# A change to a kernel

A Trainium2 kernel in raw Bass. Each change is traced through the code before it is run; then its result is given, and at the end why.

## The inputs

From the reference program:

~~~python
kernel_name = 'mk_gnn_resnorm_d2_gnn_r8_0d7f06'
~~~

The reference program's inputs, by name, type and shape:

~~~text
x: float32 [12500, 128]
src: int32 [212500]
dst: int32 [212500]
edge_attr_128: float32 [212500, 128]
L0_gnn_WQ: float32 [128, 128]
L0_gnn_WK: float32 [128, 128]
L0_gnn_WV: float32 [128, 128]
L0_gnn_WE: float32 [128, 128]
L0_gnn_bn_gamma: float32 [128]
L0_gnn_bn_beta: float32 [128]
L1_gnn_W: float32 [128, 128]
L1_gnn_att_src: float32 [128]
L1_gnn_att_dst: float32 [128]
L1_gnn_bias_gat: float32 [128]
L1_gnn_W1: float32 [128, 128]
L1_gnn_b1: float32 [128]
L1_gnn_g1: float32 [128]
L1_gnn_be1: float32 [128]
L1_gnn_W2: float32 [128, 128]
L1_gnn_b2: float32 [128]
L1_gnn_g2: float32 [128]
L1_gnn_be2: float32 [128]
~~~

## The kernel

This version passes the check below. Parts that the changes do not touch are left out, as marked.

~~~python
from contextlib import ExitStack
import concourse.bass as bass
from concourse import mybir
F32 = mybir.dt.float32
I32 = mybir.dt.int32
ALU = mybir.AluOpType
ACT = mybir.ActivationFunctionType
AX = mybir.AxisListType.X
P = 128
D = 128
H = 8
DH = D // H
# ... lines 13 to 18 left out
CE = 512
K = CE // P
U, V = 8, 16
B = 8
STAGES = 3
NC = -(-(-(-E // CE)) // V) * V
# ... lines 25 to 29 left out
LAST = E - (NC - 1) * CE
# ... lines 31 to 37 left out
LEAD = 2
# ... lines 39 to 41 left out
ROW0 = 2 * D + H
# ... lines 43 to 48 left out
    def __init__(self, eng, sem, start=0):
        self.eng, self.sem, self.start, self.n = eng, sem, start, 0
# ... lines 51 to 56 left out
def lead(eng, sems, by):
    for sem in sems:
        eng.sem_inc(sem, by)
# ... lines 60 to 108 left out
def row(ap, i):
    entry = ap[bass.ds(i, 1)]
    return entry.rearrange("a p k d -> p (a k) d") if len(ap.shape) == 4 else entry.rearrange("a p k -> p (a k)")
def before(i, slot, each, slots):
    return (i - slot) * (each // slots)
def landed(i, slot, each, slots):
    return before(i, slot, each, slots) + each
def build(nc, xt, xk, src_cols, dst_rows, dst_cols, edges, weights, vectors, out):
    with ExitStack() as ctx:
        def sb(name, shape, dt=F32):
            return ctx.enter_context(nc.sbuf_tensor(name, shape, dt))
        def dram(name, shape, dt=F32):
            return nc.dram_tensor(name, shape, dt, kind="Internal").ap()
        m = {}
        m["q_table"] = dram("q_table", [NP, D])
        m["kv_table"] = dram("kv_table", [NP, 2 * D])
        m["xl_table"] = dram("xl_table", [NP, ROW1])
        m["ad_row"] = dram("ad_row", [NP])
        m["x1t_table"] = dram("x1t_table", [P, NP])
        m["den_rows"] = dram("den_rows", [H, NP])
        m["inv_rows"] = dram("inv_rows", [H, NP])
        m["den_row1"] = dram("den_row1", [NP])
        m["inv_row1"] = dram("inv_row1", [NP])
        m["local_table"] = dram("local_table", [NC, CE])
        m["base_table"] = dram("base_table", [NC], I32)
        m["far_table"] = dram("far_table", [NC], I32)
        m["acc"] = sb("acc", [P, 2, NP])
        m["dst_local"] = sb("dst_local", [P, NC, K])
        m["base_row"] = sb("base_row", [P, NC + 1], I32)
        m["w"] = sb("w", [P, 7, D])
        m["vec"] = sb("vec", [P, 11])
        m["ident"] = sb("ident", [P, P])
        m["iota"] = sb("iota", [P, W])
        m["shifts"] = sb("shifts", [P, SHIFTS])
        m["used"] = []
        m["passed"] = ctx.enter_context(nc.semaphore("passed"))
        m["rows_in"] = [ctx.enter_context(nc.semaphore(f"rows_in{i}")) for i in range(V)]
        m["power"] = sb("power", [P, T])
        edges0(nc, m, xk, src_cols, dst_rows, dst_cols, edges, weights, vectors)
        far_windows0(nc, m, src_cols, edges)
        m["third"] = sb("third", [P, NP])
        nodes0(nc, m, xt)
        edges1(nc, m, src_cols)
        far_windows1(nc, m, src_cols)
        nodes1(nc, m, out)
def edges0(nc, m, xk, src_cols, dst_rows, dst_cols, edges, weights, vectors):
    with ExitStack() as ctx:
        sem = lambda name: counted(nc, ctx, m, name)
        sb = lambda name, shape, dt=F32: ctx.enter_context(nc.sbuf_tensor(name, shape, dt))
        ps = lambda name, shape: ctx.enter_context(nc.psum_tensor(name, shape, F32))
        acc = m["acc"]
        weights_in, rows_in, cols_in = sem("weights_in"), sem("rows_in"), sem("cols_in")
        xk_in = [sem(f"xk_in{piece}") for piece in range(len(XK_PIECES))]
        base_ready, base_stored, base_back = sem("base_ready"), sem("base_stored"), sem("base_back")
        ident_zero, made, step, scratch_free = sem("ident_zero"), sem("made"), sem("pro_step"), sem("scratch_free")
        projected, taken = sem("projected"), sem("taken")
        kv_stored = [sem(f"kv_stored{s}") for s in range(STAGES)]
        q_stored = [sem(f"q_stored{s}") for s in range(2)]
        rows = acc[0:CR, 0, 0:CJ * CE].rearrange("p (j e) -> p j e", e=CE)
        low = acc[0:CR, 0, CJ * CE:2 * CJ * CE].rearrange("p (j e) -> p j e", e=CE)
        rows_i = acc[0:CR, 0, 2 * CJ * CE:3 * CJ * CE].bitcast(I32).rearrange("p (j e) -> p j e", e=CE)
        cols_i = acc[:, 0, 3 * CJ * CE:3 * CJ * CE + NC * K].bitcast(I32).rearrange("p (c k) -> p c k", k=K)
        nodes_x = acc[:, 1, :].rearrange("p (g k q) -> p g k q", k=T, q=P)
        base_f = sb("base_f", [P, CJ])
        base_i = sb("base_i", [P, CJ], I32)
        far_f = sb("far_f", [P, CJ])
        far_i = sb("far_i", [P, CJ], I32)
        base_all_i = sb("base_all_i", [P, NC], I32)
        base_all = sb("base_all", [P, NC])
        far_row = sb("far_row", [P, NC + 1])
        kv_out = sb("kv_out", [P, STAGES, T, 2 * D])
        q_out = sb("q_out", [P, 2, T, D])
        kv_rows = m["kv_table"].rearrange("(g p k) d -> g p (k d)", k=T, p=P)
        q_rows = m["q_table"].rearrange("(g p k) d -> g p (k d)", k=T, p=P)
        src_in = [sem(f"src_in{i}") for i in range(2)]
        edge_in = [sem(f"edge_in{u}") for u in range(4)]
        window_in = [sem(f"window_in{u}") for u in range(4)]
        kv_in = m["rows_in"][0:U]
        local_in = [sem(f"local_in{u}") for u in range(4)]
        local_ready, local_stored, line_made = sem("local_ready"), sem("local_stored"), sem("line_made")
# ... lines 189 to 195 stand in the diff
        qw = sb("qw", [W, 4, D])
        local = sb("local", [W, 4, CE])
        line = sb("line", [P, 1])
        kv = sb("kv_g", [P, U, K, ROW0])
        hot = sb("hot", [P, 4, K, W])
        hott = sb("hott", [W, 2, CE])
        prod = sb("prod", [P, CE])
        score = sb("score", [P, 2, K * H])
        sums = sb("sums", [W, 2, D + H])
        ps_pair = ps("ps_pair", [P, 2, 2, CE])
# ... lines 206 to 212 stand in the diff
        @block.sync
        def _(sp):
            sp.dma_start(rows_i, dst_rows.rearrange("(p j) e -> p j e", j=CJ)).then_inc(rows_in, 16)
            sp.dma_start(cols_i, dst_cols).then_inc(cols_in, 16)
            def load_src(first, i):
                sp.dma_start(idx[:, i], src_cols[:, bass.ds(first, B * K)]).then_inc(src_in[i], 16)
            def load_edges(c, u):
                sp.dma_start(eat[:, u % 4], edges[bass.ds(c, 1)].rearrange("a d e -> d (a e)")).then_inc(edge_in[u % 4], 16)
            bases = base_registers(sp, regs, V, "sp0_base")
            def load_window(u, j):
                base = known_base(nc, sp, bases[j])
                sp.dma_start(qw[:, u % 4], m["q_table"][bass.ds(base, W), :]).then_inc(window_in[u % 4], 16)
            def load_local(c, u):
                sp.dma_start(local[:, u % 4], m["local_table"][bass.ds(c, 1), :].partition_broadcast(W)).then_inc(local_in[u % 4], 16)
            load_src(0, 0)
            load_src(B * K, 1)
            sp.wait_ge(base_ready, 1)
            sp.dma_start(m["base_table"].rearrange("(p j) -> p j", j=CJ), base_i[0:CR, :]).then_inc(base_stored, 16)
            sp.dma_start(m["far_table"].rearrange("(p j) -> p j", j=CJ), far_i[0:CR, :]).then_inc(base_stored, 16)
            def store_kv(g):
                sp.wait_ge(taken, 2 * g + 2)
                sp.dma_start(kv_rows[g], kv_out[:, g % STAGES].rearrange("p k d -> p (k d)")).then_inc(kv_stored[g % STAGES], 16)
            sp.wait_ge(local_ready, 1)
            sp.dma_start(m["local_table"].rearrange("(p j) e -> p j e", j=CJ), low).then_inc(local_stored, 16)
            for g in range(6):
                store_kv(g)
            sp.wait_ge(base_stored, 32)
            sp.dma_start(m["base_row"][0:1, 0:NC], m["base_table"].unsqueeze(0)).then_inc(base_back, 16)
            sp.dma_start(m["base_row"][FAR_ROW:FAR_ROW + 1, 0:NC], m["far_table"].unsqueeze(0)).then_inc(base_back, 16)
            sp.dma_start(base_all_i[:], m["base_table"].partition_broadcast(P)).then_inc(base_back, 16)
            for g in range(6, NG):
                store_kv(g)
            sp.wait_ge(local_stored, 16)
            for u in range(4):
                load_local(u, u)
                load_edges(u, u)
            for g in range(NG):
                sp.wait_ge(taken, 2 * NG + g + 1)
                sp.dma_start(q_rows[g], q_out[:, g % 2].rearrange("p k d -> p (k d)")).then_inc(q_stored[g % 2], 16)
            sp.wait_ge(base_back, 48)
            for s in range(2):
                sp.wait_ge(q_stored[s], 16 * ((NG + 1 - s) // 2))
            load_bases(sp, m, bases[0:4], 0)
            for u in range(4):
                load_window(u, u)
            def body(c, v, peeled):
                if v == 0:
                    load_bases(sp, m, bases[0:V - 4] if peeled else bases, c + 4)
                sp.wait_ge(spread, c + 1 + LEAD)
                if not (peeled and c + 4 >= NC):
                    load_local(c + 4, v)
                    load_edges(c + 4, v)
                    load_window(v, v)
                if v % B == 5 and not (peeled and c + 11 >= NC):
                    sp.wait_ge(kv_in[7], landed(c, v % U, 16 * K, U))
                    load_src((c - v) * K + (v // B + 2) * (B * K), v // B)
            over_chunks(sp, body, NC, V)
        @block.gpsimd
        def _(pool):
            nc.gpsimd.memset(m["ident"][:], 0.0).then_inc(ident_zero, 1)
            pool.wait_ge(ident_zero, 1)
            nc.gpsimd.affine_select(out=m["ident"][:], in_=m["ident"][:], compare_op=ALU.not_equal, fill=1.0,
                                    base=0, pattern=[[-1, P]], channel_multiplier=1).then_inc(made, 1)
            nc.gpsimd.iota(m["iota"][:], pattern=[[1, W]], base=0, channel_multiplier=0,
                           allow_small_or_imprecise_dtypes=True).then_inc(made, 1)
            nc.gpsimd.iota(m["shifts"][:], pattern=[[W, SHIFTS]], base=0, channel_multiplier=0,
                           allow_small_or_imprecise_dtypes=True).then_inc(made, 1)
            nc.gpsimd.memset(m["power"][:], -0.5).then_inc(made, 1)
            nc.gpsimd.iota(line[:], pattern=[[0, 1]], base=0, channel_multiplier=1,
                           allow_small_or_imprecise_dtypes=True).then_inc(made, 1)
            pool.wait_ge(scratch_free, 1)
            pool.wait_ge(local_stored, 16)
            nc.gpsimd.memset(acc[:, 0], 0.0).then_inc(clear, 1)
            def gather(c, v, last=False):
                u, i = v % U, v // B
                if u == 0:
                    pool.wait_ge(src_in[i], landed(c, v, 16, V))
                alone(pool, m["passed"])
                for k in range(-(-LAST // P) if last else K):
                    nc.gpsimd.indirect_dma_start(
                        out=kv[:, u, k, 0:2 * D], out_offset=None, in_=m["kv_table"],
                        in_offset=bass.IndirectOffsetOnAxis(ap=idx[:, i, u * K + k:u * K + k + 1],
                                                            axis=0)).then_inc(kv_in[u], 16)
            for s in range(STAGES):
                pool.wait_ge(kv_stored[s], 16 * (-(-(NG - s) // STAGES)))
            for u in range(U):
                gather(u, u)
            def body(c, v, peeled):
                pool.wait_ge(summed, c + 1 + LEAD)
                gather(c + U, (v + U) % V, peeled and c + U == NC - 1)
            over_chunks(pool, body, NC - U, V)
            pool.wait_ge(made, 5)
            pool.wait_ge(clear, 1)
        @block.tensor
        def _(pe):
            lead(pe, [spread, summed, turned], LEAD)
            wkv = m["w"][:, WK:WV + 1, :].rearrange("p a d -> p (a d)")
            pe.wait_ge(weights_in, 32)
            for g in range(NG):
                for piece, (first, end) in enumerate(XK_PIECES):
                    if g == first:
                        pe.wait_ge(xk_in[piece], 16)
                if g >= 2:
                    pe.wait_ge(taken, 2 * g - 2)
                for k in range(T):
                    mm = nc.tensor.matmul(ps_pair[:, g % 2, k // 2, at(k % 2, 2 * D)], nodes_x[:, g, k], wkv, start=True, stop=True)
                    if k % 2 == 1:
                        mm.then_inc(projected, 1)
            for g in range(NG):
                pe.wait_ge(taken, 2 * NG - 2 + g // 2 * 2 if g < 4 else 2 * NG + g - 3)
                for k in range(T):
                    mm = nc.tensor.matmul(ps_pair[:, 1 - g % 4 // 2, g % 2, at(k, D)], nodes_x[:, g, k], m["w"][:, WQ], start=True, stop=True)
                mm.then_inc(projected, 1)
            pe.wait_ge(made, 5)
            pe.wait_ge(taken, 3 * NG)
            def spread_out(c, u, first=False):
                b = u % 2
                pe.wait_ge(edge_in[u % 4], landed(c, u % 4, 16, 4))
                if not first:
                    pe.wait_ge(gated, c - 1 + LEAD)
                for k in range(K):
                    nc.tensor.matmul(ps_eh[:, b, k], eat[:, u % 4, at(k, P)], m["w"][:, WE], start=True, stop=True)
                pe.wait_ge(window_in[u % 4], landed(c, u % 4, 16, 4))
                pe.wait_ge(hott_ready, c + 1)
                for k in range(K):
                    mm = nc.tensor.matmul(ps_q[:, b, k], hott[:, b, at(k, P)], qw[:, u % 4], start=True, stop=True)
                mm.then_inc(spread, 1)
            def sum_up(c, u):
# ... lines 341 to 346 stand in the diff
                                          start=(k == 0), stop=(k == K - 1))
                mm.then_inc(summed, 1)
# ... lines 349 to 355 stand in the diff
                                 start=True, stop=True).then_inc(turned, 1)
            spread_out(0, 0, True)
            spread_out(1, 1, True)
            def body(c, u, peeled):
                sum_up(c, u)
                if not (peeled and c + 2 >= NC):
                    spread_out(c + 2, (u + 2) % U)
                turn_sums(c, u)
            over_chunks(pe, body, NC, U)
        @block.scalar
        def _(act):
            act.dma_start(m["w"][:], weights).then_inc(weights_in, 16)
# ... lines 368 to 374 stand in the diff
                for half in range(2):
                    act.wait_ge(projected, 2 * g + half + 1)
                    nc.scalar.activation(kv_out[:, g % STAGES, 2 * half:2 * half + 2].rearrange("p k d -> p (k d)"),
                                         ps_pair[:, g % 2, half], ACT.Identity).then_inc(taken, 1)
            for g in range(NG):
                if g >= 2:
                    act.wait_ge(q_stored[g % 2], 16 * (g // 2))
                act.wait_ge(projected, 2 * NG + g + 1)
                nc.scalar.activation(q_out[:, g % 2].rearrange("p k d -> p (k d)"), ps_pair[:, 1 - g % 4 // 2, g % 2],
                                     ACT.Identity, scale=DH ** -0.5).then_inc(taken, 1)
            def keep_sums(c, u):
                b = u % 2
                act.wait_ge(summed, c + 1 + LEAD)
                act.wait_ge(turned, c - 1 + LEAD)
# ... lines 389 to 396 stand in the diff
                if not (peeled and c + 1 >= NC):
                    weigh(c + 1, (u + 1) % U)
            over_chunks(act, body, NC, U)
        @block.vector
        def _(dve):
            do = Steps(dve, step).ordered
            dve.wait_ge(rows_in, 16)
            do(nc.vector.tensor_copy(rows, rows_i))
            do(nc.vector.tensor_scalar(low, rows, 0.0, FAR, ALU.is_lt, ALU.mult))
            do(nc.vector.tensor_tensor(low, low, rows, ALU.add))
            do(nc.vector.tensor_reduce(base_f[0:CR, :], low, AX, ALU.min))
            do(nc.vector.tensor_reduce(far_f[0:CR, :], rows, AX, ALU.max))
            do(nc.vector.tensor_copy(base_i[0:CR, :], base_f[0:CR, :]))
            do(nc.vector.tensor_tensor(far_f[0:CR, :], far_f[0:CR, :], base_f[0:CR, :], ALU.subtract))
            nc.vector.tensor_copy(far_i[0:CR, :], far_f[0:CR, :]).then_inc(base_ready, 1)
            dve.wait_ge(base_ready, 1)
            nc.vector.tensor_tensor(low, rows, base_f[0:CR, :].unsqueeze(2).to_broadcast([CR, CJ, CE]),
                                    ALU.subtract).then_inc(local_ready, 1)
            dve.wait_ge(cols_in, 16)
            do(nc.vector.tensor_copy(m["dst_local"][:], cols_i))
            dve.sem_inc(scratch_free, 1)
            dve.wait_ge(base_back, 48)
            do(nc.vector.tensor_copy(base_all[:], base_all_i[:]))
            do(nc.vector.tensor_tensor(m["dst_local"][:], m["dst_local"][:],
                                       base_all[:].unsqueeze(2).to_broadcast([P, NC, K]), ALU.subtract))
            reach = far_row[FAR_ROW:FAR_ROW + 1]
            do(nc.vector.tensor_copy(reach[:, 0:NC], m["base_row"][FAR_ROW:FAR_ROW + 1, 0:NC]))
            do(nc.vector.tensor_reduce(reach[:, NC:NC + 1], reach[:, 0:NC], AX, ALU.max))
            do(nc.vector.tensor_copy(m["base_row"][FAR_ROW:FAR_ROW + 1, NC:NC + 1], reach[:, NC:NC + 1]))
            dve.wait_ge(made, 5)
            do(nc.vector.memset(ps_turn[:, :, 0:2 * W], 0.0))
            do(nc.vector.tensor_copy(ps_iota, m["iota"][:]))
            lead(dve, [gated, added], LEAD)
            def one_hot(c, u):
                nc.vector.tensor_tensor(hot[:, u % 4],
                                        m["dst_local"][:, bass.ds(c, 1), :].rearrange("p a k -> p (a k)")
                                        .unsqueeze(2).to_broadcast([P, K, W]),
                                        ps_iota.unsqueeze(1).to_broadcast([P, K, W]),
                                        ALU.is_equal).then_inc(hot_ready, 1)
            def one_hot_turned(c, u):
                dve.wait_ge(local_in[u % 4], landed(c, u % 4, 16, 4))
                nc.vector.tensor_scalar(hott[:, u % 2], local[:, u % 4], line[0:W], None, ALU.is_equal).then_inc(hott_ready, 1)
            def attend(c, u):
                b = u % 2
                short = 16 * (K - -(-LAST // P)) if isinstance(c, int) and c == NC - 1 else 0
                flat = lambda v: v.rearrange("p k d -> p (k d)")
                dve.wait_ge(spread, c + 1 + LEAD)
                dve.wait_ge(kv_in[u], landed(c, u, 16 * K, U) - short)
                nc.vector.tensor_tensor(prod[:].rearrange("p (k d) -> p k d", d=D), ps_q[:, b],
                                        kv[:, u, :, 0:D], ALU.mult).then_inc(mult, 1)
# ... lines 447 to 452 stand in the diff
                nc.vector.tensor_scalar(score[:, b], score[:, b], CLIP, -CLIP, ALU.min, ALU.max).then_inc(scored, 1)
# ... lines 454 to 460 stand in the diff
                b = u % 2
                window = acc[:, 0:2, bass.ds(known_base(nc, dve, bases[u]), W)]
                dve.wait_ge(turned, c + 1 + LEAD)
                dve.wait_ge(added, c + LEAD)
                nc.vector.tensor_tensor(window, window, ps_turn[:, b, 0:2 * W].rearrange("p (a w) -> p a w", w=W),
                                        ALU.add).then_inc(added, 1)
            for c in range(3):
                one_hot(c, c)
            one_hot_turned(0, 0)
            one_hot_turned(1, 1)
            dve.wait_ge(projected, 3 * NG)
            nc.vector.memset(acc[:, 1], ATTN_EPS).then_inc(clear, 1)
            attend(0, 0)
            one_hot_turned(2, 2)
            value(0, 0)
            dve.wait_ge(clear, 2)
            def body(c, u, peeled):
                if u == 0:
                    load_bases(dve, m, bases, c)
                if not (peeled and c + 1 >= NC):
                    attend(c + 1, (u + 1) % U)
                if not (peeled and c + 3 >= NC):
                    one_hot(c + 3, (u + 3) % U)
                    one_hot_turned(c + 3, (u + 3) % U)
                if not (peeled and c + 1 >= NC):
                    value(c + 1, (u + 1) % U)
                add_up(c, u)
            over_chunks(dve, body, NC, U)
def far_windows0(nc, m, src_cols, edges):
    with ExitStack() as ctx:
        sem = lambda name: counted(nc, ctx, m, name)
        sb = lambda name, shape, dt=F32: ctx.enter_context(nc.sbuf_tensor(name, shape, dt))
        ps = lambda name, shape: ctx.enter_context(nc.psum_tensor(name, shape, F32))
        src_in, edge_in, kv_in = sem("far0_src_in"), sem("far0_edge_in"), sem("far0_kv_in")
        hot_ready, turned, copied = sem("far0_hot_ready"), sem("far0_turned"), sem("far0_copied")
        spread, scored, weighed = sem("far0_spread"), sem("far0_scored"), sem("far0_weighed")
        valued, summed, added, step = sem("far0_valued"), sem("far0_summed"), sem("far0_added"), sem("far0_step")
        idx = sb("far0_idx", [P, K], I32)
        eat = sb("far0_eat", [P, CE])
        qw = sb("far0_qw", [W, D])
        kv = sb("far0_kv", [P, K, 2 * D])
        nodes = sb("far0_nodes", [P, W])
        hot = sb("far0_hot", [P, K, W])
        hott = sb("far0_hott", [W, CE])
        prod, score, pex = sb("far0_prod", [P, K, D]), sb("far0_score", [P, K * H]), sb("far0_pex", [P, K, H])
        ps_hott = ps("far0_ps_hott", [P, CE])
        ps_eh, ps_q, ps_sum = ps("far0_ps_eh", [P, K, D]), ps("far0_ps_q", [P, K, D]), ps("far0_ps_sum", [P, CE])
        block = ctx.enter_context(nc.Block())
        @block.sync
        def _(sp):
            def body(c, j, visit):
                sp.dma_start(idx[:], src_cols[:, at(c, K)]).then_inc(src_in, 16)
                base = window_base(nc, sp, m, c, j)
                sp.dma_start(qw[:], m["q_table"][bass.ds(base, W), :]).then_inc(edge_in, 16)
                sp.dma_start(eat[:], edges[bass.ds(c, 1)].rearrange("a d e -> d (a e)")).then_inc(edge_in, 16)
                sp.wait_ge(added, visit * 2)
            over_far_windows(sp, m, body)
        @block.gpsimd
        def _(pool):
            def body(c, j, visit):
                pool.wait_ge(src_in, visit * 16)
                alone(pool, m["passed"])
                for k in range(K):
                    nc.gpsimd.indirect_dma_start(
                        out=kv[:, k], out_offset=None, in_=m["kv_table"],
                        in_offset=bass.IndirectOffsetOnAxis(ap=idx[:, k:k + 1], axis=0)).then_inc(kv_in, 16)
            over_far_windows(pool, m, body)
        @block.tensor
        def _(pe):
            def body(c, j, visit):
                pe.wait_ge(edge_in, visit * 32)
                pe.wait_ge(hot_ready, visit)
                alone(pe, m["passed"])
                for k in range(K):
                    mm = nc.tensor.transpose(ps_hott[0:W, at(k, P)], hot[:, k], m["ident"][:])
                mm.then_inc(turned, 1)
                pe.wait_ge(copied, visit)
                alone(pe, m["passed"])
                for k in range(K):
                    nc.tensor.matmul(ps_q[:, k], hott[:, at(k, P)], qw[:], start=True, stop=True)
# ... lines 541 to 543 left out
                pe.wait_ge(valued, visit)
                alone(pe, m["passed"])
                for k in range(K):
                    nc.tensor.matmul(ps_sum[:, 0:W], kv[:, k, D:2 * D], hot[:, k], start=(k == 0), stop=(k == K - 1))
                for k in range(K):
                    mm = nc.tensor.matmul(ps_sum[0:H, W:2 * W], pex[:, k], hot[:, k], start=(k == 0), stop=(k == K - 1))
                mm.then_inc(summed, 1)
            over_far_windows(pe, m, body)
        @block.scalar
        def _(act):
            def body(c, j, visit):
# ... lines 555 to 557 left out
                nc.scalar.activation(pex[:].rearrange("p k h -> p (k h)"), score[:], ACT.Exp).then_inc(weighed, 1)
            over_far_windows(act, m, body)
        @block.vector
        def _(dve):
            dve.sem_inc(step, 4)
            def body(c, j, visit):
                do = Steps(dve, step, visit * 4).ordered
                do(nc.vector.tensor_tensor(nodes[:], m["iota"][:], m["shifts"][:, bass.ds(j, 1)].to_broadcast([P, W]),
                                           ALU.add))
                nc.vector.tensor_tensor(hot[:], m["dst_local"][:, bass.ds(c, 1), :].rearrange("p a k -> p (a k)")
                                        .unsqueeze(2).to_broadcast([P, K, W]),
                                        nodes[:].unsqueeze(1).to_broadcast([P, K, W]),
# ... lines 570 to 572 left out
                do(nc.vector.tensor_tensor(prod[:], ps_q[:], kv[:, :, 0:D], ALU.mult))
                do(nc.vector.tensor_tensor(prod[:], prod[:], ps_eh[:], ALU.mult))
                do(nc.vector.tensor_reduce(score[:], prod[:].rearrange("p k (h d) -> p (k h) d", d=DH), AX, ALU.add))
                nc.vector.tensor_scalar(score[:], score[:], CLIP, -CLIP, ALU.min, ALU.max).then_inc(scored, 1)
                dve.wait_ge(weighed, visit)
                values = kv[:, :, D:2 * D].rearrange("p k (h d) -> p k h d", d=DH)
                nc.vector.tensor_tensor(values, values, pex[:].unsqueeze(3).to_broadcast([P, K, H, DH]),
                                        ALU.mult).then_inc(valued, 1)
                base = window_base(nc, dve, m, c, j)
                window, weights = m["acc"][:, 0, bass.ds(base, W)], m["acc"][0:H, 1, bass.ds(base, W)]
                dve.wait_ge(summed, visit)
                nc.vector.tensor_tensor(weights, weights, ps_sum[0:H, W:2 * W], ALU.add).then_inc(added, 1)
                nc.vector.tensor_tensor(window, window, ps_sum[:, 0:W], ALU.add).then_inc(added, 1)
                dve.wait_ge(added, visit * 2)
# ... lines 587 to 602 left out
def nodes0(nc, m, xt):
    with ExitStack() as ctx:
        sem = lambda name: counted(nc, ctx, m, name)
        sb = lambda name, shape, dt=F32: ctx.enter_context(nc.sbuf_tensor(name, shape, dt))
        ps = lambda name, shape: ctx.enter_context(nc.psum_tensor(name, shape, F32))
# ... lines 608 to 639 left out
        ps_y = ps("ps_y", [P, 2, T, D])
        ps_x1t = ps("ps_x1t", [P, G])
        ps_xl = ps("ps_xl", [P, T, 2 * D])
        ps_xlt = ps("ps_xlt", [P, G])
        ps_logit = ps("ps_logit", [P, G])
        ps_ad = ps("ps_ad", [P, G])
        table = m["xl_table"].rearrange("(g k p) d -> g p k d", k=T, p=P)
        block = ctx.enter_context(nc.Block())
        den = sb("den0", [P, H * NP // P])
        def inverse_back(eng, heads):
            for piece, (first, end) in enumerate(PIECES):
                for h in heads:
                    eng.dma_start(acc[h * DH:(h + 1) * DH, 1, first * G:end * G],
                                  m["inv_rows"][h, first * G:end * G].partition_broadcast(DH)).then_inc(inv_in[piece], 16)
        @block.sync
        def _(sp):
            sp.dma_start(m["den_rows"], acc[0:H, 1, :]).then_inc(den_out, 16)
# ... lines 657 to 659 left out
            sp.dma_start(den[:], m["den_rows"].rearrange("h (a n) -> (h a) n", a=P // H)).then_inc(den_in, 16)
            sp.wait_ge(inverted, 1)
            sp.dma_start(m["inv_rows"].rearrange("h (a n) -> (h a) n", a=P // H), den[:]).then_inc(inv_out, 16)
            sp.wait_ge(inv_out, 16)
            inverse_back(sp, range(0, H, 2))
            lead(sp, [*x1t_out, *row_out], DMA_LEAD)
            def body(g, s):
# ... lines 667 to 670 left out
                sp.dma_start(m["ad_row"][at(g, G)].unsqueeze(0), ad[:, s]).then_inc(row_out[s], 16)
# ... lines 672 to 692 left out
        def _(pe):
            lead(pe, [x1_turned], LEAD)
# ... lines 695 to 730 left out
        def _(act):
            lead(act, [row_ready], LEAD)
            act.wait_ge(inv_out, 16)
            inverse_back(act, range(1, H, 2))
# ... lines 735 to 769 left out
        def _(dve):
            lead(dve, [taken, y_ready, kept], LEAD)
# ... lines 772 to 780 left out
            for piece, (first, end) in enumerate(PIECES):
                dve.wait_ge(inv_in[piece], 16 * H)
# ... lines 783 to 800 left out
            do(nc.vector.tensor_tensor(wa_both[:], wa[:, 0:1].to_broadcast([P, P]), wa[:, 1:2].to_broadcast([P, P]), ALU.add))
# ... lines 802 to 837 left out
def edges1(nc, m, src_cols):
    with ExitStack() as ctx:
        sem = lambda name: ctx.enter_context(nc.semaphore(name))
        sb = lambda name, shape, dt=F32: ctx.enter_context(nc.sbuf_tensor(name, shape, dt))
        ps = lambda name, shape: ctx.enter_context(nc.psum_tensor(name, shape, F32))
# ... lines 843 to 849 left out
        weighed, summed, rescaled, added, set_up = sem("weighed1"), sem("summed1"), sem("rescaled"), sem("added1"), sem("set_up")
# ... lines 851 to 863 left out
        ps_lg = ps("ps_lg", [P, 4, G])
        lg, fade = ps_lg[:, :, 0:K * W].rearrange("p b (k w) -> p b k w", w=W), ps_lg[:, :, K * W:(K + 1) * W]
        ps_tops = ps("ps_tops", [P, 2, G])
        ps_top, ps_max = ps_tops[:, :, 0:P], ps_tops[:, :, P:P + W]
        ps_sum = ps("ps_sum1", [P, 2, CE // 2])
        ps_iota = ps("ps_iota1", [P, G])[:, 0:W]
# ... lines 870 to 898 left out
        def _(pool):
# ... lines 900 to 910 left out
            def body(c, u, peeled):
                pool.wait_ge(summed, c + 1 + LEAD)
# ... lines 913 to 915 left out
        def _(pe):
            lead(pe, [summed], LEAD)
# ... lines 918 to 921 left out
            def spread_max(c, u):
                pe.wait_ge(column, c + 1)
                nc.tensor.matmul(ps_max[:, u % 2, 0:W], col[:, u % 2:u % 2 + 1].to_broadcast([W, P]),
                                 m["ident"][0:W, 0:W], start=True, stop=True).then_inc(spread, 1)
            def sum_up(c, u):
# ... lines 927 to 930 left out
                nc.tensor.matmul(ps_sum[:, b, W:2 * W], ones, pws[:, b], start=True, stop=True).then_inc(summed, 1)
# ... lines 932 to 945 left out
        def _(act):
            lead(act, [weighed], LEAD)
            bases = base_registers(act, regs, V + 2, "act1_base")
            def weigh(c, u, j, first=False):
# ... lines 950 to 952 left out
                if not first:
                    act.wait_ge(summed, c - 1 + LEAD)
                nc.scalar.copy(third[:, bass.ds(base, W)], newm[:, b]).then_inc(max_written, 1)
                nc.scalar.activation(fade[:, u % 4], drop[:, b], ACT.Exp)
                nc.scalar.activation(pw[:, b], lg[:, u % 4], ACT.Exp).then_inc(weighed, 1)
            def logits(c, u, first=False):
                if not first:
                    act.wait_ge(weighed, c - 3 + LEAD)
# ... lines 961 to 981 left out
        def _(dve):
# ... lines 983 to 985 left out
            def find_off(c, u):
# ... lines 987 to 989 left out
                nc.vector.tensor_tensor(off[:], m["dst_local"][:, bass.ds(c, 1), :].rearrange("p a k -> p (a k)")
                                        .unsqueeze(2).to_broadcast([P, K, W]),
                                        ps_iota.unsqueeze(1).to_broadcast([P, K, W]),
# ... lines 993 to 1015 left out
            def shift(c, u, running):
# ... lines 1017 to 1019 left out
                nc.vector.tensor_tensor(lg[:, u % 4], lg[:, u % 4], newm[:, b].unsqueeze(1).to_broadcast([P, K, W]),
                                        ALU.subtract).then_inc(shifted, 1)
            def sum_slots(c, u):
                dve.wait_ge(weighed, c + 1 + LEAD)
                nc.vector.tensor_reduce(pws[:, u % 2], pw[:, u % 2].rearrange("p k w -> p w k"), AX,
                                        ALU.add).then_inc(slots_summed, 1)
            def rescale(c, u, j):
                window = acc[:, 0:2, bass.ds(known_base(nc, dve, bases[j]), W)]
                dve.wait_ge(weighed, c + 1 + LEAD)
                nc.vector.tensor_tensor(window, window, fade[:, u % 4].unsqueeze(1).to_broadcast([P, 2, W]),
                                        ALU.mult).then_inc(rescaled, 1)
                return window
            def add_up(c, u, window):
                dve.wait_ge(rescaled, c + 1)
                dve.wait_ge(summed, c + 1 + LEAD)
                nc.vector.tensor_tensor(window, window, ps_sum[:, u % 2, 0:2 * W].rearrange("p (a w) -> p a w", w=W),
                                        ALU.add).then_inc(added, 1)
# ... lines 1037 to 1050 left out
            def body(c, u, peeled):
# ... lines 1052 to 1070 left out
                dve.wait_ge(added, c + 1)
            over_chunks(dve, body, NC, U)
def far_windows1(nc, m, src_cols):
    with ExitStack() as ctx:
        sem = lambda name: ctx.enter_context(nc.semaphore(name))
        sb = lambda name, shape, dt=F32: ctx.enter_context(nc.sbuf_tensor(name, shape, dt))
        ps = lambda name, shape: ctx.enter_context(nc.psum_tensor(name, shape, F32))
# ... lines 1078 to 1081 left out
        weighed, summed, added, step = sem("far1_weighed"), sem("far1_summed"), sem("far1_added"), sem("far1_step")
# ... lines 1083 to 1090 left out
        ps_top, ps_max, ps_sum = ps("far1_ps_top", [P, G]), ps("far1_ps_max", [P, G]), ps("far1_ps_sum", [P, CE])
# ... lines 1092 to 1094 left out
        def _(sp):
            def body(c, j, visit):
# ... lines 1097 to 1099 left out
                sp.wait_ge(added, visit)
# ... lines 1101 to 1112 left out
        def _(pe):
            pe.wait_ge(ones_set, 1)
            def body(c, j, visit):
# ... lines 1116 to 1119 left out
                nc.tensor.matmul(ps_max[:, 0:W], col[:].to_broadcast([W, P]), m["ident"][0:W, 0:W],
                                 start=True, stop=True).then_inc(spread, 1)
                pe.wait_ge(weighed, visit)
# ... lines 1123 to 1126 left out
                mm.then_inc(summed, 1)
            over_far_windows(pe, m, body)
        @block.scalar
        def _(act):
            def body(c, j, visit):
# ... lines 1132 to 1138 left out
                nc.scalar.activation(fade[:], drop[:], ACT.Exp)
                nc.scalar.copy(third[:, bass.ds(base, W)], newm[:])
                nc.scalar.activation(pw[:], lg[:], ACT.Exp).then_inc(weighed, 1)
            over_far_windows(act, m, body)
        @block.vector
        def _(dve):
            nc.vector.memset(ones[:], 1.0).then_inc(ones_set, 1)
            dve.sem_inc(step, 6)
            def body(c, j, visit):
                do = Steps(dve, step, visit * 6).ordered
                do(nc.vector.tensor_tensor(nodes[:], m["iota"][:], m["shifts"][:, bass.ds(j, 1)].to_broadcast([P, W]),
                                           ALU.add))
                do(nc.vector.tensor_tensor(off[:], m["dst_local"][:, bass.ds(c, 1), :].rearrange("p a k -> p (a k)")
                                           .unsqueeze(2).to_broadcast([P, K, W]),
                                           nodes[:].unsqueeze(1).to_broadcast([P, K, W]), ALU.not_equal))
# ... lines 1154 to 1164 left out
                nc.vector.tensor_tensor(lg[:], lg[:], newm[:].unsqueeze(1).to_broadcast([P, K, W]),
                                        ALU.subtract).then_inc(shifted, 1)
                window = acc[:, 0:2, bass.ds(base, W)]
                dve.wait_ge(weighed, visit)
                do(nc.vector.tensor_tensor(window, window, fade[:].unsqueeze(1).to_broadcast([P, 2, W]), ALU.mult))
                dve.wait_ge(summed, visit)
                nc.vector.tensor_tensor(window, window, ps_sum[:, 0:2 * W].rearrange("p (a w) -> p a w", w=W),
                                        ALU.add).then_inc(added, 1)
                dve.wait_ge(added, visit)
            over_far_windows(dve, m, body)
def nodes1(nc, m, out):
    with ExitStack() as ctx:
        sem = lambda name: ctx.enter_context(nc.semaphore(name))
        sb = lambda name, shape, dt=F32: ctx.enter_context(nc.sbuf_tensor(name, shape, dt))
        ps = lambda name, shape: ctx.enter_context(nc.psum_tensor(name, shape, F32))
# ... lines 1180 to 1207 left out
        ps_lin = ps("ps_lin", [P, 2, 512])
        ps_y = ps("ps_y1", [P, 2, T, D])
# ... lines 1210 to 1212 left out
        def _(sp):
            lead(sp, [*out_stored], DMA_LEAD)
            sp.dma_start(m["den_row1"].unsqueeze(0), acc[0:1, 1, :]).then_inc(den_out, 16)
# ... lines 1216 to 1249 left out
        def _(pe):
            lead(pe, [*lin, y_turned], LEAD)
# ... lines 1252 to 1271 left out
        def _(act):
            lead(act, [lin_out[0], normed], LEAD)
# ... lines 1274 to 1307 left out
        def _(dve):
            lead(dve, [y_ready, lin_out[1]], LEAD)
# ... lines 1310 to 1382 left out
def kernel(**inputs):
# ... lines 1384 to 1387 left out
    dst = np.pad(np.asarray(inputs["dst"]), (0, NC * CE - E), constant_values=-1)
    x = np.pad(np.asarray(inputs["x"]), ((0, NP - N), (0, 0)))
    arrays = {
        "xt": np.ascontiguousarray(x.T),
        "xk": np.ascontiguousarray(x.reshape(NG, P, T, D).transpose(3, 0, 2, 1)).reshape(P, NP),
        "src_cols": np.ascontiguousarray(np.pad(src, (0, NC * CE - E)).reshape(NC, K, P).transpose(2, 0, 1)).reshape(P, NC * K),
        "dst_rows": dst.reshape(NC, CE),
        "dst_cols": np.ascontiguousarray(dst.reshape(NC, K, P).transpose(2, 0, 1)),
        "edges": np.ascontiguousarray(np.pad(np.asarray(inputs["edge_attr_128"]), ((0, NC * CE - E), (0, 0)))
                                      .reshape(NC, CE, D).transpose(0, 2, 1)),
        "weights": np.ascontiguousarray(np.stack([np.asarray(inputs[n]) for n in _WEIGHTS], axis=1)),
# ... lines 1399 to 1407 left out
~~~

## The check

Each version is built for the chip and then run in the instruction-level simulator with its race detector on. The run must end, and the outputs must be finite and agree with the reference within bounds. A version can fail by a data race, a semaphore race, a deadlock, NaN or inf, wrong values, a read of memory that it has not written, or a refusal by the build. The simulator fills memory that was never written with NaN and refuses most reads of bytes that still belong to an earlier tile.

## Change 1, to the kernel above

~~~diff
--- before.py
+++ after.py
@@ -189,7 +189,7 @@
         hot_ready, hott_ready = sem("hot_ready"), sem("hott_ready")
         sums_out, turned = sem("sums_out"), sem("sums_turned")
         spread, gated, scored = sem("spread"), sem("gated"), sem("scored")
-        weighed, valued, summed, added = sem("weighed"), sem("valued"), sem("summed"), sem("added")
+        weighed, weights_kept, valued, summed, added = sem("weighed"), sem("weights_kept"), sem("valued"), sem("summed"), sem("added")
         mult, clear = sem("mult"), sem("cleared")
         idx = sb("idx", [P, 2, B * K], I32)
         eat = sb("eat", [P, 4, CE])
@@ -206,7 +206,8 @@
         ps_eh = ps_pair[:, 0].rearrange("p b (k d) -> p b k d", d=D)
         ps_q = ps_pair[:, 1].rearrange("p b (k d) -> p b k d", d=D)
         ps_sum = ps("ps_sum", [P, 2, CE // 2])
-        ps_turn = ps("ps_turn", [P, 2, CE])
+        ps_turn = ps("ps_turn", [P, 2, CE // 2])
+        ps_weight = ps("ps_weight", [P, 2, CE // 2])[:, :, 0:K * H]
         ps_iota = ps("ps_iota", [P, CE])[:, 0:W]
         regs = ctx.enter_context(ExitStack())
         block = ctx.enter_context(nc.Block())
@@ -341,6 +342,7 @@
                 b = u % 2
                 pe.wait_ge(hot_ready, c + 1)
                 pe.wait_ge(valued, c + 1)
+                pe.wait_ge(weights_kept, c + 1 + LEAD)
                 pe.wait_ge(sums_out, c - 1 + LEAD)
                 for k in range(K):
                     mm = nc.tensor.matmul(ps_sum[0:W, b, 0:D + H], hot[:, u % 4, k], kv[:, u, k, D:ROW0],
@@ -349,7 +351,7 @@
             def turn_sums(c, u):
                 b = u % 2
                 pe.wait_ge(sums_out, c + 1 + LEAD)
-                pe.wait_ge(added, c - 1 + LEAD)
+                pe.wait_ge(added, c + LEAD)
                 alone(pe, m["passed"])
                 nc.tensor.matmul(ps_turn[:, b, 0:W], sums[:, b, 0:D], m["ident"][0:W, 0:W], start=True, stop=True)
                 nc.tensor.matmul(ps_turn[0:H, b, W:2 * W], sums[:, b, D:D + H], m["ident"][0:W, 0:W],
@@ -368,7 +370,7 @@
             for piece, (first, end) in enumerate(XK_PIECES):
                 act.dma_start(acc[:, 1, first * G:end * G], xk[:, first * G:end * G]).then_inc(xk_in[piece], 16)
             act.dma_start(m["vec"][:], vectors).then_inc(weights_in, 16)
-            lead(act, [sums_out], LEAD)
+            lead(act, [sums_out, weights_kept], LEAD)
             for g in range(NG):
                 if g >= STAGES:
                     act.wait_ge(kv_stored[g % STAGES], 16 * (g // STAGES))
@@ -389,8 +391,9 @@
                 nc.scalar.copy(sums[:, b], ps_sum[0:W, b, 0:D + H]).then_inc(sums_out, 1)
             def weigh(c, u):
                 act.wait_ge(scored, c + 1)
+                nc.scalar.activation(ps_weight[:, u % 2], score[:, u % 2], ACT.Exp).then_inc(weighed, 1)
                 nc.scalar.activation(kv[:, u, :, 2 * D:ROW0], score[:, u % 2].rearrange("p (k h) -> p k h", h=H),
-                                     ACT.Exp).then_inc(weighed, 1)
+                                     ACT.Exp).then_inc(weights_kept, 1)
             weigh(0, 0)
             def body(c, u, peeled):
                 keep_sums(c, u)
@@ -447,6 +450,7 @@
                 dve.wait_ge(mult, c * 2 + 1)
                 nc.vector.tensor_tensor(prod[:], prod[:], flat(ps_eh[:, b]), ALU.mult).then_inc(gated, 1)
                 dve.wait_ge(gated, c + 1 + LEAD)
+                dve.wait_ge(weights_kept, c - 1 + LEAD)
                 nc.vector.tensor_reduce(score[:, b], prod[:].rearrange("p (h d) -> p h d", d=DH), AX,
                                         ALU.add).then_inc(mult, 1)
                 dve.wait_ge(mult, c * 2 + 2)
@@ -454,7 +458,8 @@
             def value(c, u):
                 dve.wait_ge(weighed, c + 1)
                 values = kv[:, u, :, D:2 * D].rearrange("p k (h d) -> p k h d", d=DH)
-                nc.vector.tensor_tensor(values, values, kv[:, u, :, 2 * D:ROW0].unsqueeze(3).to_broadcast([P, K, H, DH]),
+                weights = ps_weight[:, u % 2].rearrange("p (k h) -> p k h", h=H)
+                nc.vector.tensor_tensor(values, values, weights.unsqueeze(3).to_broadcast([P, K, H, DH]),
                                         ALU.mult).then_inc(valued, 1)
             bases = base_registers(dve, regs, U, "dve0_base")
             def add_up(c, u):
~~~

### Trace

1. The hunks, in order.
- Hunk 1 adds the semaphore `weights_kept`.
- Hunk 2 halves `ps_turn` to `[P, 2, CE // 2]` and adds `ps_weight`, `[P, 2, CE // 2]` cut to columns `0:K * H`.
- Hunk 3 adds `pe.wait_ge(weights_kept, c + 1 + LEAD)` to `sum_up`.
- Hunk 4 moves the `added` wait of `turn_sums` from `c - 1 + LEAD` to `c + LEAD`.
- Hunk 5 leads `weights_kept` by LEAD = 2.
- Hunk 6 makes `weigh` two Exp activations: into `ps_weight[:, u % 2]` (increments `weighed`), then into `kv[:, u, :, 2 * D:ROW0]` (increments `weights_kept`).
- Hunk 7 adds `dve.wait_ge(weights_kept, c - 1 + LEAD)` before the reduce into `score[:, b]`.
- Hunk 8 makes `value` read `ps_weight[:, u % 2]` instead of `kv`.

2. PSUM space. The Trainium skill, "PSUM — Partial Sum Buffer", gives 8 banks of 2 KiB per partition. It also states that two engines on one bank and quadrant at once collide, even at different columns. Bytes per partition before: `ps_pair` 2·2·512·4 = 8192, `ps_sum` 2·256·4 = 2048, `ps_turn` 4096, `ps_iota` 2048, total 16384. After: 8192 + 2048 + 2048 + 2048 + 2048 = 16384. It fits exactly. Both slots of `ps_turn` now share one bank, and so do both slots of `ps_weight`.

3. Shapes. K·H = 4·8 = 32 columns, matching `score` `[P, 2, K * H]`, within 256. `ps_turn[:, b, 0:2 * W]` needs 2W ≤ 256. W is defined in lines left out, but the passing `edges1` declares `ps_sum1` as `[P, 2, CE // 2]` and slices `ps_sum[:, u % 2, 0:2 * W]`, which bounds 2W by 256. The activation writes fp32 to PSUM, and `value` has one PSUM input, both within that page's rules. The memset `ps_turn[:, :, 0:2 * W]` still covers the partitions H and up of `W:2 * W` that `add_up` reads.

4. Does `turn_sums` collide with `add_up` in the shared bank? `added` starts at 2. `turn_sums(c)` waits `added >= c + 2`: c = 0 passes on the lead, c = 1 needs 3 (`add_up(0)` complete), c = 9 needs 11 (`add_up(8)`), the last needs `add_up(NC - 2)`. `add_up(c)` waits `turned >= c + 1 + LEAD`, posted by the last matmul of `turn_sums(c)`; the Trainium skill, "TensorE: Matmul & The Clock Gate", states that matmuls end in program order. Writer and reader strictly alternate. The memset against `turn_sums(0)`: it goes through `do` ahead of the first `one_hot`, whose `hot_ready` gates `sum_up(0)`, `keep_sums(0)` and so `turn_sums(0)`; the body of `ordered` is left out.

5. Can the tighter wait stall? PE body c runs `sum_up(c)`, `spread_out(c + 2)`, `turn_sums(c)`. `add_up(c - 1)` ends DVE body c − 1, which needs `spread` of chunk c (PE body c − 2), `weighed` of chunk c, and `turned` of c − 1. `weigh(c)` sits in ACT body c − 1 after `keep_sums(c - 1)`, which needs `summed` of c − 1 and `turned` of c − 3. Everything lies in PE bodies before c, so no cycle forms.

6. Counts of `weights_kept`. After `weigh(c)` it is 2 + c + 1. `sum_up(0)` waits for 3, `sum_up(7)` for 10, the last for NC + 2, which NC calls of `weigh` reach. The matmul's read of `kv[:, u, k, D:ROW0]` thus follows the second activation. In `attend(c)` the wait is c + 1: chunks 0 and 1 pass on the lead, chunk 2 needs 3, the second activation of `weigh(0)`, the last reader of `score[:, 0]`. `ps_weight[:, u % 2]` is written by `weigh(c)` before `value(c)` passes `weighed >= c + 1`. The lead is posted by `act` ahead of its own increments.

7. The `ps_weight` bank: can ScalarE write while VectorE reads? DVE order: `attend(0)`, `one_hot_turned(2)`, `value(0)`, then body c: `attend(c + 1)`, `one_hot(c + 3)`, `one_hot_turned(c + 3)`, `value(c + 1)`, `add_up(c)`. Accesses to test: `value(c)` reading against `weigh(c + 1)` writing the other slot of the same bank, and `weigh(c + 2)` writing the same slot.
- ACT body c is `keep_sums(c)` then `weigh(c + 1)`. `keep_sums(c)` waits `act.wait_ge(summed, c + 1 + LEAD)`.
- `summed` reaches that value only from `sum_up(c)`, which waits `pe.wait_ge(valued, c + 1)`.
- c = 0: `value(0)` completes, `valued` = 1; `sum_up(0)` gives `summed` = 3; ACT passes and only then issues `weigh(1)`. c = 5: `valued` 6, `summed` 8, `weigh(6)`. Last: `weigh(NC - 1)` follows `value(NC - 2)` likewise.
- The other way, `value(c + 1)` waits for `weighed >= c + 2`, and the next write, `weigh(c + 2)`, follows `value(c + 1)` by the same chain.
The bank alternates between write and read through completion semaphores; the `summed` wait closes the question.

8. Neighbours of the added activation. Both read `score[:, u % 2]` after `scored >= c + 1` and write disjoint memory. `keep_sums` before them touches `ps_sum` and `sums`, another bank. Is the second activation's write of `kv[:, u, :, 256:264]` ordered? The earlier reader is `sum_up(c - 8)`, covered by the `summed` wait of `keep_sums(c - 1)`. The gather into slot u writes only `0:2 * D` and waits `summed` of the chunk that held the slot, which now follows `weights_kept`. `value(c)` may overlap the second activation but writes columns 128:256 and no longer reads 256:264.

9. First writes of `ps_weight[:, b]` from `weigh(c - 2)` against `weigh(c)`, same engine: `value(c - 2)` waited for the first and lies upstream of the second by step 7. The reduce in `attend(c)` overwrites `score[:, b]`, also read by the first activation of `weigh(c - 2)`; `value(c - 2)` earlier in the DVE stream already waited `weighed >= c - 1`, so that read is complete.

10. Values. Both activations compute the same Exp of the same 32 columns in (k h) order, and the rearrange in `value` restores `p k h`. For the last chunk, `kv` slots not gathered hold earlier finite rows, scaled once more by a clipped weight, equal to the number read from `kv` before the change. `over_chunks`, `counted` and `alone` are left out.

11. Weighing. Space fits to the byte, counts are reachable, and no wait cycle appears. The riskiest new access is ScalarE's write of `ps_weight[:, u % 2]` into the bank VectorE reads in `value`; `act.wait_ge(summed, c + 1 + LEAD)` behind `pe.wait_ge(valued, c + 1)` closes it. Next is the shared `ps_turn` bank, closed by `pe.wait_ge(added, c + LEAD)`. The version is expected to pass.

Verdict before the run: it passes the check (chance of passing: 88 in 100).

### Result

The version passed the check. It also gave the right result on a Trainium2 chip.

## Why change 1 passed

A near version failed with a data race:

~~~text
PsumBankConflict: PSUM bank conflict (core 0): PE WRITE(ps_turn) and the earlier DVE READ(ps_turn) both use PSUM bank 5, partitions 0-31, and nothing orders them: the earlier instruction is DVE instruction #37 and engine PE is only synchronized with DVE instructions through #36.
Prior Instruction I-2566 : DVE TensorTensor out=[dt.float32@acc_set:R[DVE_tmp_2569][[25600, 128], [12800, 2], [1, 64]]] in=[dt.float32@acc_set:R[DVE_tmp_2569][[25600, 128], [12800, 2], [1, 64]], dt.float32@ps_turn_set:[[512, 128], [1, 128]]] op=AluOpType.add  update:S[added]++1
[cut]
~~~

From that version to this one:

~~~diff
--- before.py
+++ after.py
@@ -352,5 +352,5 @@
                 b = u % 2
                 pe.wait_ge(sums_out, c + 1 + LEAD)
-                pe.wait_ge(added, c - 1 + LEAD)
+                pe.wait_ge(added, c + LEAD)
                 alone(pe, m["passed"])
                 nc.tensor.matmul(ps_turn[:, b, 0:W], sums[:, b, 0:D], m["ident"][0:W, 0:W], start=True, stop=True)
~~~

The most fragile place is the halved `ps_turn`. At `[P, 2, CE // 2]` each slot is 256 · 4 = 1024 bytes, so both slots lie in one 2 KiB bank. The deciding rule comes from the Trainium skill, "PSUM — Partial Sum Buffer": two engines on one bank and quadrant collide even at disjoint columns. The message applies the same rule.

The near version kept `pe.wait_ge(added, c - 1 + LEAD)`. With `added` led by 2, `turn_sums(c)` then waits only for `add_up(c - 2)`, so it can write one slot while `add_up(c - 1)` still reads the other. The message shows that gap: PE WRITE(ps_turn) against the DVE TensorTensor that updates `added`, in bank 5, with PE synchronized through #36 while the reader is #37. The message does not name the chunk; by the counts of `added` and `turned`, `add_up(c - 1)` is the one read of `ps_turn` that `turn_sums(c)` leaves unordered. In the kernel before the change the same wait was safe because each slot, 2048 bytes, filled a bank of its own.

`pe.wait_ge(added, c + LEAD)` makes `turn_sums(1)` wait for 3, which is `add_up(0)` complete, and `dve.wait_ge(turned, c + 1 + LEAD)` orders the other direction. The second shared bank, `ps_weight`, is held by `pe.wait_ge(valued, c + 1)` followed by `act.wait_ge(summed, c + 1 + LEAD)`; no run of a version without that chain is shown.

The trace in hindsight. Step 4 decided it: the shared bank from step 2, then the count of `added` (3 for c = 1, 11 for c = 9). Step 11 ranked the `ps_weight` bank above `ps_turn`; only `ps_turn` has a failing run behind it. Step 3 bounded W through `ps_sum1` because its definition is left out; the message's `[1, 64]` shows W = 64, so 2W = 128. Step 4's memset ordering rested on the left-out body of `ordered`, step 10 on `over_chunks`, `counted` and `alone`, and step 2 on allocation without padding. The pass settles these for the check, and the chip run gave the right result.

To carry over. When a double-buffered PSUM tensor shrinks so that both slots share one 2 KiB bank and quadrant, recount the writer's wait: that wait, or an earlier one on the writer's engine, must cover the other engine's read of the previous chunk, not only the read two chunks back that freed the same slot.
